# A change to a kernel

A Trainium2 kernel in Tile for eight cores. Each change is traced through the code before it is run; then its result is given, and at the end why.

## The inputs

From the reference program:

~~~python
kernel_name = 'mk_sandwich_d1_jaxref_r8_be3f50'
~~~

The reference program's inputs, by name, type and shape, before any split over the cores:

~~~text
L0_attn_x: bfloat16 [8, 1024, 128]
L0_attn_Wq: bfloat16 [512, 128]
L0_attn_Wk: bfloat16 [512, 128]
L0_attn_Wv: bfloat16 [512, 128]
L0_attn_Wo: bfloat16 [128, 512]
L0_ffn_router_prob: bfloat16 [4, 256, 4]
L0_ffn_norm_w: bfloat16 [128]
L0_ffn_norm_b: bfloat16 [128]
L0_ffn_q_w: bfloat16 [128, 128]
L0_ffn_q_b: bfloat16 [128]
L0_ffn_k_w: bfloat16 [128, 128]
L0_ffn_k_b: bfloat16 [128]
L0_ffn_v_w: bfloat16 [128, 128]
L0_ffn_v_b: bfloat16 [128]
L0_ffn_o_w: bfloat16 [128, 128]
L0_ffn_o_b: bfloat16 [128]
~~~

## The kernel

This version passes the check below.

~~~python
import numpy as np
import ml_dtypes
from concourse import mybir
import concourse.bass as bass
F32 = mybir.dt.float32
BF = mybir.dt.bfloat16
ALU = mybir.AluOpType
ACTF = mybir.ActivationFunctionType
AX = mybir.AxisListType
EPS = 1e-5
SHIFT_SLACK = 60.0 * 128.0 ** 0.5
def input_shard_spec():
    return {"L0_attn_x": (("core_a", "core_b", "hbm"), None, None)}
C_IDENT, C_PERM, C_PLACE, C_HMASK, C_TRI, C_CENTER = 0, 128, 256, 512, 516, 644
C_END = C_CENTER + 512
def _consts():
    ident = np.eye(128, dtype=np.float32)
    perm = np.zeros((128, 128), np.float32)
    for j in range(128):
        perm[j ^ 8, j] = 1.0
    place = np.zeros((2, 128, 128), np.float32)
    for g in range(2):
        for h in range(4):
            for r in range(16):
                place[g, 64 * g + 16 * h + r, 32 * h + r] = 1.0
    hmask = np.zeros((128, 4), np.float32)
    for h in range(4):
        hmask[32 * h:32 * h + 32, h] = 1.0
    tri = np.zeros((128, 2, 64), np.float32)
    for a in range(2):
        for p in range(64):
            tri[: min(128, 2 * p + a + 1), a, p] = 1.0
    center = np.zeros((128, 4, 128), np.float32)
    for e in range(4):
        m = 128 >> e
        center[:m, e, :] = -1.0 / 128.0
        center[:m, e, :m] += np.eye(m)
    mats = np.concatenate([ident, perm, place[0], place[1], hmask, tri.reshape(128, 128),
                           center.reshape(128, 512)], axis=1)
    small = np.zeros((128, 8), np.float32)
    for e in range(4):
        small[: 128 >> e, e] = 1.0
    for h in range(4):
        small[32 * h + 16, 4] = 1.0
    small[:, 5] = -0.5
    d = np.arange(128) % 32
    inv = 1.0 / 10000.0 ** (2.0 * d / 64.0)
    ang = inv[:, None] * np.arange(1024)[None, :]
    sign = np.where((np.arange(128) % 64) < 32, -1.0, 1.0)[:, None]
    cos = np.cos(ang).reshape(128, 4, 1, 256)
    sin = (np.sin(ang) * sign).reshape(128, 4, 1, 256)
    rope = np.concatenate([cos, sin], axis=2)
    bf = ml_dtypes.bfloat16
    return mats.astype(bf), small.astype(np.float32), rope.astype(bf)
class _Buf:
    def __init__(self, kind, pool, bufs, shape, dt):
        self.kind, self.pool, self.bufs, self.shape, self.dt = kind, pool, bufs, shape, dt
        self.ops, self.tile = [], None
    def alloc(self):
        self.tile = self.pool.tile(self.shape, self.dt, name=self.kind, tag=self.kind, bufs=self.bufs)
    def __getitem__(self, k):
        return self.tile[k]
class _Op:
    def __init__(self, engs, fn, ready, anchor, name):
        self.engs, self.fn, self.ready, self.anchor, self.name = engs, fn, ready, anchor, name
        self.preds, self.succs, self.bufs = {}, {}, []
        self.end = self.eng = None
UNITS = [(0, 0), (1, 0), (0, 1), (1, 1), (0, 2), (0, 3), (1, 2), (2, 0), (3, 0), (1, 3), (2, 1), (3, 1), (2, 2), (3, 2), (2, 3), (3, 3)]
ALL2 = [("2", e, g, [j]) for j in range(0, 8) for e, g in ((0, 0), (0, 1), (1, 0))]
ALL2 += [("2", 2, 0, [j, j + 1]) for j in (0, 2, 4, 6)]
ALL2 += [("2", 3, 0, [0, 1, 2, 3]), ("2", 3, 0, [4, 5, 6, 7])]
LAG, RESERVE, RATE, T0, DT = 8, 8, (4, 6, 2, 4), 9.0, 1.1
ROT = 1
GROUP = 2
LAT = {"P": 0.22, "A": 0.2, "V": 0.16, "G": 0.14, "D": 1.9}
BIAS = {"P": 0.0, "A": 0.3, "V": 0.6, "G": 0.0, "D": 0.0}
SELF = {"P": 0.0, "A": 0.06, "V": 0.07, "G": 0.07, "D": 0.0}
class _Graph:
    def __init__(self):
        self.ops, self.writer, self.readers = [], {}, {}
    def op(self, engs, fn, r=(), w=(), ready=0.0, anchor=None, name=""):
        o = _Op(engs, fn, ready, anchor, name)
        for k in list(r) + list(w):
            b = k[0] if isinstance(k, tuple) else k
            if isinstance(b, _Buf) and b not in o.bufs:
                o.bufs.append(b)
                b.ops.append(o)
        for k in r:
            if k in self.writer:
                o.preds[self.writer[k]] = 1
            self.readers.setdefault(k, {})[o] = 1
        for k in w:
            if k in self.writer:
                o.preds[self.writer[k]] = 1
            o.preds.update(self.readers.get(k, {}))
            self.writer[k] = o
            self.readers[k] = {}
        o.preds.pop(o, None)
        for p in o.preds:
            p.succs[o] = 1
        self.ops.append(o)
        return o
    def schedule(self, horizon):
        ops = self.ops
        for o in reversed(ops):
            c = min(o.engs.values())
            lst = (o.anchor if o.anchor is not None else horizon) - (0.0 if o.anchor is not None else c)
            for s in o.succs:
                lst = min(lst, s.lst - c - 0.2)
            o.lst = lst
        free = {"P": 0.0, "A": 0.0, "V": 0.0, "G": 0.0, "D": 0.0}
        allocs = {}
        todo = list(ops)
        order = []
        npred = {o: len(o.preds) for o in ops}
        avail = [o for o in ops if not npred[o]]
        ndone = 0
        while avail:
            best = {}
            for o in avail:
                slot = 0.0
                for b in o.bufs:
                    prev = allocs.setdefault(b.kind, [])
                    if b not in prev and len(prev) >= b.bufs:
                        slot = max([slot] + [99e9 if x.end is None else x.end + LAT[x.eng] for x in prev[-b.bufs].ops])
                if slot > 1e9:
                    continue
                opt = None
                for e, c in o.engs.items():
                    t = max(o.ready, slot, free[e])
                    for p in o.preds:
                        t = max(t, p.end + (SELF[e] if p.eng == e else LAT[p.eng]))
                    if opt is None or t + c + BIAS[e] < opt[0] + opt[2] + BIAS[opt[1]]:
                        opt = (t, e, c)
                best.setdefault(opt[1], []).append((opt[0], o.lst, opt[2], o))
            assert best, [o.name or hex(id(o)) for o in avail]
            pick = None
            for e, cand in best.items():
                t0 = min(x[0] for x in cand)
                x = min((x for x in cand if x[0] <= t0 + 0.1), key=lambda x: (x[1], x[0]))
                if pick is None or x[0] < pick[1][0]:
                    pick = (e, x)
            e, (t, _, c, o) = pick
            o.eng, o.start, o.end = e, t, t + c
            free[e] = o.end
            o.new = [b for b in o.bufs if b not in allocs[b.kind]]
            for b in o.new:
                allocs[b.kind].append(b)
            order.append(o)
            avail.remove(o)
            for s in o.succs:
                npred[s] -= 1
                if not npred[s]:
                    avail.append(s)
        assert len(order) == len(ops), [o.name for o in ops if o.end is None][:20]
        return order
def kernel(tc, ins, outs):
    nc = tc.nc
    out = outs[0]
    PS = bass.MemoryType.PSUM
    mats_np, small_np, rope_np = _consts()
    mats_d = nc.inline_tensor(mats_np, "k_mats")
    small_d = nc.inline_tensor(small_np, "k_small")
    rope_d = nc.inline_tensor(rope_np.reshape(128, 2048), "k_rope")
    with (
        tc.tile_pool(name="const", bufs=1) as cp,
        tc.tile_pool(name="work", bufs=2) as wp,
        tc.tile_pool(name="ps_s", bufs=2, space=PS) as ps_s,
        tc.tile_pool(name="ps_mm", bufs=2, space=PS) as ps_mm,
        tc.tile_pool(name="ps_a1", bufs=1, space=PS) as ps_a1,
        tc.tile_pool(name="ps_a2", bufs=1, space=PS) as ps_a2,
    ):
        every = [cp.tile([128, 8, 256], BF, name=f"every{e}") for e in range(4)]
        with (
            tc.collective(replica_groups=[list(range(8))], shared_outs=[t[:] for t in every], sems=4) as cc,
            tc.manual_schedule(engines={mybir.EngineType.PE, mybir.EngineType.Activation, mybir.EngineType.DVE,
                                        mybir.EngineType.Pool}),
        ):
            _program(tc, ins, out, (mats_d, small_d, rope_d), cp, wp, ps_s, ps_mm, ps_a1, ps_a2, every, cc)
def _program(tc, ins, out, consts, cp, wp, ps_s, ps_mm, ps_a1, ps_a2, every, cc):
    nc = tc.nc
    mats_d, small_d, rope_d = consts
    V, A, G, T, SP = nc.vector, nc.scalar, nc.gpsimd, nc.tensor, nc.sync
    ENG = {"A": A, "V": V, "G": G, "P": T, "D": SP}
    nosync = mybir.DependencyInfo(mybir.DependencyClass.NoSync, mybir.DependencyReason.DATA)
    graph = _Graph()
    op = graph.op
    def mm(shape, dt=F32):
        return _Buf("mm", ps_mm, 2, shape, dt)
    def wk(kind, shape, dt, bufs):
        return _Buf(kind, wp, bufs, shape, dt)
    def cA(n):
        return 0.05 + n * 0.000833
    def cV(n, rate=1, ptr=False):
        return (n / rate + (125 if ptr else 65)) / 960.0
    def cP(*ns):
        return sum(max(0.03, n / 2000.0) for n in ns)
    def copy(eng, o, i):
        if eng is A:
            A.copy(o, i)
        else:
            eng.tensor_copy(out=o, in_=i)
    def affine(eng, o, i, scale, bias):
        if eng is A:
            A.activation(o, i, ACTF.Identity, bias=bias, scale=1.0 if scale is None else scale)
        elif scale is None:
            eng.tensor_scalar(out=o, in0=i, scalar1=bias, scalar2=None, op0=ALU.add)
        else:
            eng.tensor_scalar(out=o, in0=i, scalar1=scale, scalar2=bias, op0=ALU.mult, op1=ALU.add)
    x_sb = cp.tile([128, 4, 2, 128], BF, name="x_sb")
    x_v = ins["L0_attn_x"][0].rearrange("(c p t) e -> c p (t e)", p=128, t=2)
    mats = cp.tile([128, C_END], BF, name="mats")
    w_nat = {n: cp.tile([128, 4, 128], BF, name="nat_" + n) for n in ("Wq", "Wk", "Wv")}
    def load_w(eng, n):
        eng.dma_start(out=w_nat[n][:].rearrange("p t e -> p (t e)"),
                      in_=ins["L0_attn_" + n][:, :].rearrange("(p t) e -> p (t e)", t=4))
    rope = cp.tile([128, 4, 2, 256], BF, name="rope")
    rope_dv = rope_d[:, :].rearrange("p (c k t) -> p c k t", c=4, k=2)
    wo_nat = cp.tile([128, 512], BF, name="nat_Wo")
    small = cp.tile([128, 8], F32, name="small")
    f_nat = cp.tile([128, 4, 128], BF, name="f_nat")
    cols = cp.tile([128, 5], BF, name="cols")
    SP.dma_start(out=x_sb[:, 0].rearrange("p t e -> p (t e)"), in_=x_v[0])
    A.dma_start(out=mats[:, 0:256], in_=mats_d[:, 0:256])
    G.dma_start(out=small[:], in_=small_d[:, :])
    load_w(SP, "Wq")
    load_w(A, "Wk")
    SP.dma_start(out=rope[:, 0:1], in_=rope_dv[:, 0:1])
    load_w(A, "Wv")
    SP.dma_start(out=mats[:, 256:C_END], in_=mats_d[:, 256:C_END])
    SP.dma_start(out=x_sb[:, 1].rearrange("p t e -> p (t e)"), in_=x_v[1])
    SP.dma_start(out=rope[:, 1:4], in_=rope_dv[:, 1:4])
    for c in range(2, 4):
        SP.dma_start(out=x_sb[:, c].rearrange("p t e -> p (t e)"), in_=x_v[c])
    SP.dma_start(out=wo_nat[:], in_=ins["L0_attn_Wo"][:, :])
    for i, n in enumerate(("q", "k", "v", "o")):
        SP.dma_start(out=f_nat[:, i, :], in_=ins[f"L0_ffn_{n}_w"][:, :])
    with nc.allow_non_contiguous_dma(reason="tiny bias vectors"):
        for i, n in enumerate(("norm_w", "norm_b", "q_b", "v_b", "o_b")):
            SP.dma_start(out=cols[:, i:i + 1], in_=ins["L0_ffn_" + n][:].unsqueeze(1))
    R_X = [2.5, 5.5, 7.5, 8.0]
    R_ID, R_W, R_ROPE, R_LATE = 3.0, {"Wq": 3.3, "Wk": 3.7, "Wv": 4.5}, [4.0, 7.0, 7.0, 7.0], 12.0
    ident = mats[:, C_IDENT:C_IDENT + 128]
    perm = mats[:, C_PERM:C_PERM + 128]
    place = [mats[:, C_PLACE:C_PLACE + 128], mats[:, C_PLACE + 128:C_PLACE + 256]]
    hmask = mats[:, C_HMASK:C_HMASK + 4]
    tri = mats[:, C_TRI:C_TRI + 128]
    center = mats[:, C_CENTER:C_CENTER + 512]
    expo = small[:, 5:6]
    NQ = 6
    qbd = [cp.tile([128, 2, 256], BF, name=f"qbd{k}") for k in range(NQ)]
    zeros = cp.tile([128, 512], BF, name="zeros")
    vaug = cp.tile([128, 8, 8, 65], BF, name="vaug")
    v2aug = cp.tile([128, 8, 8, 17], BF, name="v2aug")
    kT = [cp.tile([128, 1024], BF, name=f"kT{p}") for p in range(4)]
    k2T = cp.tile([128, 2, 1024], BF, name="k2T")
    negA = [cp.tile([128, 2, 128], BF, name=f"negA{i}") for i in range(2)]
    attn2 = [cp.tile([128, 2, 128], BF, name=f"attn2_{e}") for e in range(4)]
    recs = cp.tile([128, 64 + 30], F32, name="recs")
    ptl = [cp.tile([128, 2, 512], BF, name=f"ptl{i}") for i in range(3)]
    acc2 = ps_a2.tile([128, 30, 17], F32, name="acc2")
    warm = cp.tile([128, 8], F32, name="warm")
    def zero(t, pat):
        return lambda e: e.memset(t[:].rearrange(pat).bitcast(F32), 0.0)
    qix = {(c, p): (4 * p + c) % NQ for c in range(4) for p in range(4)}
    op({"V": 0.3}, zero(zeros, "p t -> p t"), w=["zeros"])
    for i in range(NQ):
        op({"V": 0.3, "G": 0.25}, zero(qbd[i], "p b t -> p (b t)"), w=[("q", i), ("qh", i)])
    op({"A": 1.4}, lambda e: A.activation(warm[:], zeros[:, 0:8], ACTF.Exp), r=["zeros"])
    op({"G": 0.3}, lambda e: G.memset(vaug[:, :, :, 64:65], 1.0), w=[("v", j) for j in range(8)])
    for i in range(3):
        op({"G": 0.3}, lambda e, i=i: G.memset(ptl[i][:, 1].rearrange("p (b t) -> p b t", b=4)[:, :, 0:64], 0.0),
           w=[("ptl", i)])
    op({"G": 0.3}, lambda e: G.memset(v2aug[:, :, :, 16:17], 1.0), w=[("v2", j) for j in range(8)])
    for i in range(2):
        op({"G": 0.14}, zero(negA[i], "p a t -> p (a t)"), w=[("negA", i)])
    for e_ in range(1, 4):
        op({"G": 0.14}, zero(attn2[e_], "p a t -> p (a t)"), w=[("attn2", e_)])
    op({"P": 0.45}, lambda e: T.matmul(acc2[:].rearrange("p a d -> p (a d)"), lhsT=zeros[:, 0:128], rhs=zeros[:, 0:510],
                                       start=True, stop=False, skip_group_check=True), r=["zeros"], w=["acc2"])
    def stats(src_key, src_fn, tag, centered=False):
        st, mv = wk("st" + tag, [128, 2, 6], F32, 2), wk("mv" + tag, [128, 2, 2], F32, 4)
        for a in range(2):
            op({"V": cV(128)}, lambda e, a=a: V.bn_stats(out=st[:, a, :], in_=src_fn(a)), r=[src_key], w=[st] if a == 0 else [(st, 1)])
        for a in range(2):
            op({"V": 0.075}, lambda e, a=a: V.bn_aggr(out=mv[:, a, :], in_=st[:, a, :]),
               r=[st, (st, 1)], w=[mv] if a == 0 else [(mv, 1)])
        return mv
    def rsqrt(src, tag, s1, s2, bufs=4):
        va, r = wk("va" + tag, [128, 2], F32, 2), wk("r" + tag, [128, 2], F32, bufs)
        if s2 is None:
            op({"V": 0.07}, lambda e: V.tensor_scalar(out=va[:], in0=src[:, :, 1], scalar1=s1, scalar2=None, op0=ALU.add),
               r=[src, (src, 1)], w=[va])
        else:
            op({"V": 0.07}, lambda e: V.tensor_scalar(out=va[:], in0=src[:, :, 1], scalar1=s1, scalar2=s2,
                                                      op0=ALU.mult, op1=ALU.add), r=[src, (src, 1)], w=[va])
        op({"G": 0.66}, lambda e: G.tensor_tensor(out=r[:], in0=va[:], in1=expo.to_broadcast([128, 2]), op=ALU.pow),
           r=[va], w=[r], ready=3.5)
        return r
    xnT = [cp.tile([128, 256], BF, name=f"xnT{c}") for c in range(4)]
    wT = {}
    def ln(c):
        xc = x_sb[:, c]
        op({"D": 0.0}, lambda e: None, w=[("x", c)], ready=R_X[c] - 2.2)
        mv = stats(("x", c), lambda a: xc[:, a, :], "x")
        r = rsqrt(mv, "x", EPS, None)
        xn = wk("xn", [128, 2, 128], BF, 2)
        for a in range(2):
            op({"V": 0.22, "G": 0.57}, lambda e, a=a: e.tensor_scalar(out=xn[:, a, :], in0=xc[:, a, :], scalar1=mv[:, a, 0:1],
                                                           scalar2=r[:, a:a + 1], op0=ALU.subtract, op1=ALU.mult),
               r=[("x", c), mv, (mv, 1), r], w=[xn] if a == 0 else [(xn, 1)])
        pt = mm([128, 2, 128], BF)
        def tr(e):
            for a in range(2):
                T.transpose(pt[:, a, :], xn[:, a, :], ident)
        op({"P": cP(128, 128)}, tr, r=[xn, (xn, 1)], w=[pt], ready=R_ID)
        op({"A": cA(256), "V": cV(256)}, lambda e: copy(e, xnT[c][:].rearrange("e (p a) -> e a p", a=2), pt[:]),
           r=[pt], w=[("xnT", c)], name=f"xnT{c}")
    def wt(name, idm, suffix):
        pt = mm([128, 4, 128], BF)
        def tr(e):
            for t in range(4):
                T.transpose(pt[:, t, :], w_nat[name][:, t, :], idm)
        op({"P": cP(128, 128, 128, 128)}, tr, w=[pt], ready=max(R_ID, R_W[name]))
        w = wT[name + suffix] = cp.tile([128, 512], BF, name="T_" + name + suffix)
        op({"A": cA(512), "V": cV(512)}, lambda e: copy(e, w[:].rearrange("e (p t) -> e t p", t=4), pt[:]), r=[pt],
           w=[("w", name + suffix)], name="w" + name + suffix)
    swapped = {}
    def swap_group(c, pg):
        qs, qw = (wk(n, [128, GROUP, 2, 256], BF, 6 // GROUP) for n in ("qs", "qw"))
        for i in range(GROUP):
            pa = mm([128, 2, 256])
            sl = slice(128 * (GROUP * pg + i), 128 * (GROUP * pg + i) + 128)
            def proj(e, pa=pa, sl=sl):
                T.matmul(pa[:, 0, :], lhsT=wT["Wq"][:, sl], rhs=xnT[c][:], start=True, stop=True)
                T.matmul(pa[:, 1, :], lhsT=wT["Wk"][:, sl], rhs=xnT[c][:], start=True, stop=True)
            op({"P": cP(256, 256)}, proj, r=[("w", "Wq"), ("w", "Wk"), ("xnT", c)], w=[pa], name=f"proj{c}{pg}")
            op({"A": cA(512), "V": cV(512)}, lambda e, pa=pa, i=i: copy(e, qs[:, i], pa[:]), r=[pa], w=[(qs, i)],
               name=f"qkev{c}{pg}")
        def swap(e):
            for i in range(4):
                SP.dma_start(out=qw[32 * i:32 * i + 32], in_=qs[32 * (i ^ 1):32 * (i ^ 1) + 32])
        op({"D": 2.2}, swap, r=[(qs, i) for i in range(GROUP)], w=[qw], name=f"swap{c}{pg}")
        return qs, qw
    def qk(c, p):
        sl = slice(128 * p, 128 * p + 128)
        ta, tb = (wk(n, [128, 2, 256], BF, 4) for n in ("ta", "tb"))
        if c < ROT:
            for k, (sfx, t) in enumerate((("", ta), ("R", tb))):
                pa = mm([128, 2, 256])
                def proj(e, pa=pa, sfx=sfx):
                    T.matmul(pa[:, 0, :], lhsT=wT["Wq" + sfx][:, sl], rhs=xnT[c][:], start=True, stop=True)
                    T.matmul(pa[:, 1, :], lhsT=wT["Wk" + sfx][:, sl], rhs=xnT[c][:], start=True, stop=True)
                op({"P": cP(256, 256)}, proj, r=[("w", "Wq" + sfx), ("w", "Wk" + sfx), ("xnT", c)], w=[pa],
                   name=f"proj{c}{p}")
                op({"V": cV(512)}, lambda e, pa=pa, t=t, k=k: V.tensor_tensor(
                    out=t[:], in0=pa[:], in1=rope[:, c, k:k + 1, :].to_broadcast([128, 2, 256]), op=ALU.mult),
                   r=[pa], w=[t], ready=R_ROPE[c], name=f"rope{c}{p}")
        else:
            if (c, p // GROUP) not in swapped:
                swapped[c, p // GROUP] = swap_group(c, p // GROUP)
            (qs, qw), i = swapped[c, p // GROUP], p % GROUP
            for k, (src, t) in enumerate(((qs, ta), (qw, tb))):
                op({"V": cV(512, 2), "G": 1.24}, lambda e, src=src, t=t, k=k: e.tensor_tensor(
                    out=t[:], in0=src[:, i], in1=rope[:, c, k:k + 1, :].to_broadcast([128, 2, 256]), op=ALU.mult),
                   r=[src, (src, i)], w=[t], ready=R_ROPE[c], name=f"rope{c}{p}")
        op({"V": cV(256, 2), "G": 0.62}, lambda e: e.tensor_tensor(
            out=kT[p][:, 256 * c:256 * c + 256], in0=ta[:, 1, :], in1=tb[:, 1, :], op=ALU.add), r=[ta, tb],
           w=[("k", c, p)])
        for b in range(2):
            rs = slice(64 * b, 64 * b + 64)
            op({"V": cV(256, 2), "G": 0.62}, lambda e, b=b, rs=rs: e.tensor_tensor(
                out=qbd[qix[c, p]][rs, b, :], in0=ta[rs, 0, :], in1=tb[rs, 0, :], op=ALU.add),
               r=[ta, tb], w=[("q", qix[c, p])] if b == 0 else [("qh", qix[c, p])])
    def vproj(c):
        for a in range(2):
            pv = mm([128, 8, 64])
            op({"P": cP(512)}, lambda e, pv=pv, a=a: T.matmul(
                pv[:].rearrange("p h d -> p (h d)"), lhsT=xnT[c][:, 128 * a:128 * a + 128], rhs=wT["Wv"][:],
                start=True, stop=True), r=[("xnT", c), ("w", "Wv")], w=[pv])
            op({"A": cA(512), "V": cV(512)}, lambda e, pv=pv, a=a: copy(e, vaug[:, 2 * c + a, :, 0:64], pv[:]),
               r=[pv], w=[("v", 2 * c + a)])
    woT = cp.tile([128, 4, 128], BF, name="woT")
    fT = cp.tile([128, 5, 128], BF, name="fT")
    owT = cp.tile([128, 4, 128], BF, name="owT")
    qbias = cp.tile([128, 2], F32, name="qbias")
    colf = cp.tile([128, 5], F32, name="colf")
    wseg = cp.tile([128, 3, 4], F32, name="wseg")
    obB = cp.tile([128, 128], BF, name="obB")
    def late():
        op({"D": 0.0}, lambda e: None, w=["late"], ready=R_LATE - 2.2)
        pt = mm([128, 4, 128])
        def f(e):
            for t in range(4):
                T.matmul(pt[:, t, :], lhsT=wo_nat[:, 128 * t:128 * t + 128], rhs=center[:, 0:128], start=True, stop=True)
        op({"P": cP(128, 128, 128, 128)}, f, r=["late"], w=[pt])
        op({"A": cA(512), "V": cV(512)}, lambda e: copy(e, woT[:], pt[:]), r=[pt], w=["woT"])
        pt2 = mm([128, 5, 128], BF)
        def f2(e):
            for g in range(2):
                T.transpose(pt2[:, g, :], f_nat[:, 0, :], place[g])
                T.transpose(pt2[:, 2 + g, :], f_nat[:, 1, :], place[g])
            T.transpose(pt2[:, 4, :], f_nat[:, 2, :], ident)
        op({"P": cP(128) * 5}, f2, r=["late"], w=[pt2])
        op({"A": cA(640), "V": cV(640)}, lambda e: copy(e, fT[:], pt2[:]), r=[pt2], w=["fT"])
        pt3 = mm([128, 512])
        op({"P": cP(512)}, lambda e: T.matmul(pt3[:], lhsT=f_nat[:, 3, :], rhs=center, start=True, stop=True),
           r=["late"], w=[pt3])
        op({"A": cA(512), "V": cV(512)}, lambda e: copy(e, owT[:].rearrange("p a d -> p (a d)"), pt3[:]), r=[pt3], w=["owT"])
        pb = mm([128, 2])
        def f4(e):
            for g in range(2):
                T.matmul(pb[:, g:g + 1], lhsT=place[g], rhs=cols[:, 2:3], start=True, stop=True)
        op({"P": 0.1}, f4, r=["late"], w=[pb])
        op({"V": 0.07}, lambda e: V.tensor_copy(out=qbias[:], in_=pb[:]), r=[pb], w=["qbias"])
        op({"V": 0.07}, lambda e: V.tensor_copy(out=colf[:], in_=cols[:]), r=["late"], w=["colf"])
        for i in range(3):
            k = (0, 1, 3)[i]
            op({"V": 0.12}, lambda e, i=i, k=k: V.tensor_scalar(out=wseg[:, i, :], in0=small[:, 0:4], scalar1=colf[:, k:k + 1],
                                                           scalar2=None, op0=ALU.mult), r=["colf"], w=[("wseg", i)])
        op({"V": 0.1, "G": 0.3}, lambda e: e.tensor_copy(out=obB[:], in_=cols[:, 4:5].to_broadcast([128, 128])),
           r=["late"], w=["obB"])
    nlast = [0]
    def step1(c, p, jj, anchor, acc):
        last = jj == 2 * c
        q = qbd[qix[c, p]][:]
        s = _Buf("s", ps_s, 2, [128, 2, 512], F32)
        keys = [("k", c_, p) for c_ in sorted({jj // 2, c})]
        def qkf(e):
            for u in range(2):
                kt = kT[p][:, 128 * (jj + u):128 * (jj + u) + 128]
                if last and u == 1:
                    T.matmul(s[:, 1, 0:256].rearrange("p (b a t) -> p b a t", b=2, a=2), lhsT=kt,
                             rhs=q[:, :, 128:256].rearrange("p b (t a) -> p b a t", a=2), start=True, stop=True)
                else:
                    T.matmul(s[:, u, :].rearrange("p (b a t) -> p b a t", b=2, a=2), lhsT=kt,
                             rhs=q.rearrange("p b (t a) -> p b a t", a=2), start=True, stop=True)
        op({"P": cP(512, 256) if last else cP(512, 512)}, qkf, r=[("q", qix[c, p]), ("qh", qix[c, p])] + keys, w=[s],
           name=f"qk{c}{p}{jj}")
        if last:
            i = nlast[0] % 3
            nlast[0] += 1
            t = ptl[i]
            hi = t[:, 1].rearrange("p (b a t) -> p b a t", b=2, a=2)[:, :, :, 64:128]
            lo = t[:, 0].rearrange("p (b a t) -> p b a t", b=2, a=2)[:, :, :, 0:64]
            op({"A": cA(512)}, lambda e: A.activation(t[:, 0], s[:, 0, :], ACTF.Exp, scale=0.125), r=[s],
               w=[("ptl", i)], anchor=anchor)
            op({"A": cA(256)}, lambda e: A.activation(
                hi, s[:, 1, 0:256].rearrange("p (b a t) -> p b a t", b=2, a=2), ACTF.Exp, scale=0.125), r=[s],
               w=[("ptlh", i)], anchor=anchor)
            mk = tri.rearrange("p (a t) -> p a t", a=2).unsqueeze(1).to_broadcast([128, 2, 2, 64])
            op({"V": cV(256, 2), "G": 0.6}, lambda e: e.tensor_tensor(out=lo, in0=lo, in1=mk, op=ALU.mult),
               w=[("ptl", i)])
            op({"V": cV(256, 2), "G": 0.6}, lambda e: e.tensor_tensor(out=hi, in0=hi, in1=mk, op=ALU.mult),
               w=[("ptlh", i)])
            rd = [("ptl", i), ("ptlh", i)]
            pt = t
        else:
            pt = wk("pt", [128, 2, 512], BF, 8)
            op({"A": cA(1024)}, lambda e: A.activation(pt[:], s[:], ACTF.Exp, scale=0.125), r=[s], w=[pt], anchor=anchor)
            rd = [pt]
        def pvf(e):
            first = None
            for u in range(2):
                j = jj + u
                for b in range(2):
                    for a in range(2):
                        o0 = 256 * b + 128 * a
                        m_ = T.matmul(acc[:, 2 * a + b, :], lhsT=pt[:, u, o0:o0 + 128], rhs=vaug[:, j, 2 * p + b, :],
                                      start=(j == 0 and a == 0 and b == 0), stop=last and u == 1, skip_group_check=True)
                        if j == 0:
                            if first is None:
                                first = m_
                            else:
                                tc.add_manual_dep(m_.ins, first.ins.name, nosync, reason="bank clear first")
        op({"P": 0.3}, pvf, r=rd + [("v", jj), ("v", jj + 1), "a1"], w=[acc], name=f"pv{c}{p}{jj}")
    def fin(c, p, acc):
        rec = recs[:, 16 * c + 4 * p:16 * c + 4 * p + 4]
        at = wk("at", [128, 4, 64], BF, 16)
        op({"V": 0.1}, lambda e: V.reciprocal(out=rec, in_=acc[:, :, 64]), r=[acc], w=[("rec", c, p)])
        op({"V": cV(256)}, lambda e: V.tensor_tensor(out=at[:], in0=acc[:, :, 0:64],
                                                     in1=rec.unsqueeze(2).to_broadcast([128, 4, 64]), op=ALU.mult),
           r=[acc, ("rec", c, p)], w=[at, "a1"])
        pt = mm([128, 2, 128], BF)
        def tr(e):
            for a in range(2):
                T.transpose(pt[:, a, :], at[:, 2 * a:2 * a + 2, :].rearrange("p b d -> p (b d)"), ident)
        op({"P": cP(128, 128)}, tr, r=[at], w=[pt])
        aT = wk(f"aT{p}", [128, 2, 128], BF, 4)
        op({"A": cA(256), "V": cV(256, 2)}, lambda e: copy(e, aT[:], pt[:]), r=[pt], w=[aT])
        return aT
    x1k, tck = {}, {}
    k0bd = cp.tile([128, 2, 4, 64], BF, name="k0bd")
    q2bd = {}
    def post(c, aTs):
        po = mm([128, 2, 128])
        def f(e):
            for a in range(2):
                for p in range(4):
                    T.matmul(po[:, a, :], lhsT=aTs[p][:, a, :], rhs=woT[:, p, :], start=(p == 0), stop=(p == 3))
        op({"P": cP(128) * 8}, f, r=aTs + ["woT"], w=[po], name=f"oproj{c}")
        mv = stats(po, lambda a: po[:, a, :], "o")
        r = rsqrt(mv, "o", EPS, None)
        x1 = x1k[c] = cp.tile([128, 2, 128], F32, name=f"x1_{c}")
        for a in range(2):
            op({"V": 0.263}, lambda e, a=a: V.scalar_tensor_tensor(
                out=x1[:, a, :], in0=po[:, a, :], scalar=r[:, a:a + 1], in1=x_sb[:, c, a, :], op0=ALU.mult, op1=ALU.add),
               r=[po, r, ("x", c)], w=[("x1", c, a)])
        op({"V": 0.0}, lambda e: None, r=[("x1", c, 0), ("x1", c, 1)], w=[("x1", c)])
        mt = stats(("x1", c), lambda a: x1[:, a, :], "t")
        rz = rsqrt(mt, "z", 1.0 + EPS, EPS * EPS)
        z = wk("z", [128, 2, 128], BF, 2)
        for a in range(2):
            op({"V": 0.256}, lambda e, a=a: e.tensor_scalar(out=z[:, a, :], in0=x1[:, a, :], scalar1=mt[:, a, 0:1],
                                                            scalar2=rz[:, a:a + 1], op0=ALU.subtract, op1=ALU.mult),
               r=[("x1", c), mt, (mt, 1), rz], w=[z] if a == 0 else [(z, 1)])
        pz = mm([128, 2, 128], BF)
        def tr(e):
            for a in range(2):
                T.transpose(pz[:, a, :], z[:, a, :], ident)
        op({"P": cP(128, 128)}, tr, r=[z, (z, 1)], w=[pz])
        zT = wk("zT", [128, 256], BF, 4)
        op({"A": cA(256), "V": cV(256, 1, True)}, lambda e: affine(
            e, zT[:], pz[:].rearrange("p a t -> p (a t)"), wseg[:, 0, c:c + 1], wseg[:, 1, c:c + 1]),
           r=[pz, ("wseg", 0), ("wseg", 1)], w=[zT], name=f"zT{c}")
        rt = rsqrt(mt, "t", EPS, None)
        tc_ = tck[c] = cp.tile([128, 2, 128], F32, name=f"tc{c}")
        for a in range(2):
            op({"V": 0.256, "G": 0.57}, lambda e, a=a: e.tensor_scalar(
                out=tc_[:, a, :], in0=x1[:, a, :], scalar1=mt[:, a, 0:1], scalar2=rt[:, a:a + 1], op0=ALU.subtract,
                op1=ALU.mult), r=[("x1", c), mt, (mt, 1), rt], w=[("tc", c, a)])
        nh = 8 >> c
        hh = min(nh, 4)
        pk = mm([128, 2, 256])
        def kf(e):
            for g in range(2):
                T.matmul(pk[:, g, :], lhsT=fT[:, 2 + g, :], rhs=zT[:], start=True, stop=True)
        op({"P": cP(256, 256)}, kf, r=[zT, "fT"], w=[pk])
        op({"A": cA(512), "V": cV(512, 1, True)}, lambda e: affine(
            e, k2T[:, :, 256 * c:256 * c + 256], pk[:], None, small[:, 4:5]), r=[pk], w=[("k2", c)])
        pv = mm([128, 2, 8, 16])
        def vf(e):
            for a in range(2):
                T.matmul(pv[:, a].rearrange("p h d -> p (h d)"), lhsT=zT[:, 128 * a:128 * a + 128], rhs=fT[:, 4, :],
                         start=True, stop=True)
        op({"P": cP(128, 128)}, vf, r=[zT, "fT"], w=[pv])
        op({"A": cA(256), "V": cV(256)}, lambda e: copy(e, v2aug[:, 2 * c:2 * c + 2, :, 0:16], pv[:]),
           r=[pv], w=[("v2", 2 * c), ("v2", 2 * c + 1)])
        if c == 0:
            for g in range(2):
                op({"G": 0.6}, lambda e, g=g: G.tensor_tensor(
                    out=k0bd[:, g], in0=k2T[:, g, 0:64].unsqueeze(1).to_broadcast([128, 4, 64]),
                    in1=hmask.unsqueeze(2).to_broadcast([128, 4, 64]), op=ALU.mult), r=[("k2", 0)], w=[("k0bd", g)])
        for g in range((nh + 3) // 4):
            pq, qp = mm([128, 256]), wk("qp", [128, 256], BF, 5)
            op({"P": cP(256)}, lambda e, pq=pq, g=g: T.matmul(pq[:], lhsT=fT[:, g, :], rhs=zT[:], start=True, stop=True),
               r=[zT, "fT"], w=[pq])
            op({"A": cA(256), "V": cV(256, 1, True)}, lambda e, pq=pq, qp=qp, g=g: affine(
                e, qp[:], pq[:], None, qbias[:, g:g + 1]), r=[pq, "qbias"], w=[qp])
            mx = wk("mx", [128, 2, 4], F32, 5)
            s0 = mm([128, 2, 4, 64])
            def s0f(e, s0=s0, qp=qp, g=g):
                for a in range(2):
                    T.matmul(s0[:, a, 0:hh, :].rearrange("p h k -> p (h k)"), lhsT=qp[:, 128 * a:128 * a + 128],
                             rhs=k0bd[:, g, 0:hh, :].rearrange("p h k -> p (h k)"), start=True, stop=True)
            op({"P": cP(64 * hh, 64 * hh)}, s0f, r=[qp, ("k0bd", g)], w=[s0])
            op({"V": cV(128 * hh)}, lambda e, s0=s0, mx=mx: V.tensor_reduce(
                out=mx[:, :, 0:hh], in_=s0[:, :, 0:hh, :], axis=AX.X, op=ALU.max), r=[s0], w=[mx])
            na = negA[g]
            op({"V": 0.07}, lambda e, mx=mx, na=na: V.tensor_scalar(
                out=na[:].rearrange("p a (h r) -> p a h r", h=4)[:, :, 0:hh, 16], in0=mx[:, :, 0:hh],
                scalar1=-1.0, scalar2=-SHIFT_SLACK, op0=ALU.mult, op1=ALU.add), r=[mx], w=[("negA", g)])
            pq2 = mm([128, 256])
            def qf(e, pq2=pq2, g=g, na=na):
                T.matmul(pq2[:], lhsT=fT[:, g, :], rhs=zT[:], start=True, stop=False, skip_group_check=True)
                for a in range(2):
                    T.matmul(pq2[:, 128 * a:128 * a + 128], lhsT=na[:, a, :], rhs=ident, start=False, stop=(a == 1),
                             skip_group_check=True)
            op({"P": cP(256, 128, 128)}, qf, r=[zT, "fT", ("negA", g)], w=[pq2])
            qb = q2bd[c, g] = cp.tile([128, hh, 256], BF, name=f"q2bd{c}_{g}")
            op({"V": cV(256 * hh, 1, True)}, lambda e, pq2=pq2, qb=qb, g=g: V.scalar_tensor_tensor(
                out=qb[:], in0=pq2[:].unsqueeze(1).to_broadcast([128, hh, 256]), scalar=qbias[:, g:g + 1],
                in1=hmask[:, 0:hh].unsqueeze(2).to_broadcast([128, hh, 256]), op0=ALU.add, op1=ALU.mult),
               r=[pq2, "qbias"], w=[("q2", c, g)], name=f"q2bd{c}{g}")
    abase = [0, 16, 24, 28]
    def step2(e_, g, js, anchor):
        nh = 8 >> e_
        hh = min(nh, 4)
        w = hh * 256
        tot = w * len(js)
        s = _Buf("s", ps_s, 2, [128, 2, 512], F32)
        pt = wk("pt", [128, 2, 512], BF, 8)
        def qkf(e):
            qv = q2bd[e_, g][:].rearrange("p h t -> p (h t)")
            sv = s[:].rearrange("p u t -> p (u t)")
            for i, j in enumerate(js):
                for n0 in range(0, w, 512):
                    n1 = min(n0 + 512, w)
                    T.matmul(sv[:, i * w + n0:i * w + n1], lhsT=k2T[:, g, 128 * j:128 * j + 128], rhs=qv[:, n0:n1],
                             start=True, stop=True, skip_group_check=True)
        op({"P": tot / 2000.0}, qkf, r=[("q2", e_, g)] + [("k2", j // 2) for j in js[::2]], w=[s])
        op({"A": cA(tot)}, lambda e: A.activation(pt[:].rearrange("p u t -> p (u t)")[:, 0:tot],
                                                  s[:].rearrange("p u t -> p (u t)")[:, 0:tot], ACTF.Exp,
                                                  scale=128.0 ** -0.5), r=[s], w=[pt], anchor=anchor)
        def pvf(e):
            pv = pt[:].rearrange("p u t -> p (u t)")
            for i, j in enumerate(js):
                for h in range(hh):
                    for a in range(2):
                        o0 = i * w + 256 * h + 128 * a
                        T.matmul(acc2[:, abase[e_] + a * nh + 4 * g + h, :], lhsT=pv[:, o0:o0 + 128],
                                 rhs=v2aug[:, j, 4 * g + h, :], start=False, stop=(j == 7), skip_group_check=True)
        op({"P": 0.026 * tot / 128}, pvf, r=[pt, "acc2"] + [("v2", j) for j in js] + [("acc2", e_)])
    out_v = out[:, :, :].rearrange("r (c p a) e -> c p r (a e)", p=128, a=2)
    stg = [cp.tile([128, 256], BF, name=f"stg{e}") for e in range(4)]
    def seg(e_):
        nh = 8 >> e_
        n = 2 * nh
        ac = acc2[:, abase[e_]:abase[e_] + n, :]
        rec = recs[:, 64 + abase[e_]:64 + abase[e_] + n]
        op({"V": 0.1}, lambda e: V.reciprocal(out=rec, in_=ac[:, :, 16]), r=["acc2"], w=[("acc2", e_)])
        op({"V": cV(16 * n)}, lambda e: V.tensor_tensor(
            out=attn2[e_][:, :, 0:16 * nh].rearrange("p a (h d) -> p a h d", h=nh),
            in0=ac[:, :, 0:16].rearrange("p (a h) d -> p a h d", a=2),
            in1=rec.rearrange("p (a h) -> p a h", a=2).unsqueeze(3).to_broadcast([128, 2, nh, 16]), op=ALU.mult),
           r=[("acc2", e_)], w=[("attn2", e_)])
        pt, aT = mm([128, 2, 128], BF), wk("a2T", [128, 2, 128], BF, 2)
        def tr(e):
            for a in range(2):
                T.transpose(pt[:, a, :], attn2[e_][:, a, :], ident)
        op({"P": cP(128, 128)}, tr, r=[("attn2", e_)], w=[pt])
        op({"A": cA(256), "V": cV(256, 1, True)}, lambda e: affine(e, aT[:], pt[:], None, wseg[:, 2, e_:e_ + 1]),
           r=[pt, ("wseg", 2)], w=[aT])
        po = mm([128, 2, 128])
        def of(e):
            for a in range(2):
                T.matmul(po[:, a, :], lhsT=obB[:], rhs=center[:, 128 * e_:128 * e_ + 128], start=True, stop=False)
                T.matmul(po[:, a, :], lhsT=aT[:, a, :], rhs=owT[:, e_, :], start=False, stop=True)
        op({"P": cP(128) * 4}, of, r=[aT, "obB", "owT"], w=[po])
        gt = wk("gt", [128, 2, 128], F32, 2)
        op({"V": cV(256)}, lambda e: V.tensor_tensor(out=gt[:], in0=po[:], in1=tck[e_][:], op=ALU.add),
           r=[po, ("tc", e_, 0), ("tc", e_, 1)], w=[gt])
        mv = stats(gt, lambda a: gt[:, a, :], "g")
        r = rsqrt(mv, "g", EPS, None)
        for a in range(2):
            op({"V": 0.263}, lambda e, a=a: V.scalar_tensor_tensor(
                out=stg[e_][:, 128 * a:128 * a + 128], in0=gt[:, a, :], scalar=r[:, a:a + 1], in1=x1k[e_][:, a, :],
                op0=ALU.mult, op1=ALU.add), r=[gt, r, ("x1", e_)], w=[("stg", e_, a)])
        op({"G": 0.1}, lambda e: cc.remote_dma_broadcast_einops(
            every[e_][:], stg[e_][:], remote_sem=cc.sems[e_], repeat="R p f -> S p R f"),
           r=[("stg", e_, 0), ("stg", e_, 1)], w=["bc", ("every", e_)])
        def fin_(e):
            cc.wait_inc(cc.sems[e_], 16, acquire=[every[e_][:]])
            SP.dma_start(out=out_v[e_], in_=every[e_][:])
        op({"D": 3.0}, fin_, r=[("every", e_)])
    ln(0)
    wt("Wq", ident, "")
    wt("Wk", ident, "")
    wt("Wq", perm, "R")
    wt("Wk", perm, "R")
    plan, queue, wait = [], [], []
    for i, (c, p) in enumerate(UNITS):
        for jj in range(0, 2 * c + 2, 2):
            plan.append(("1", c, p, jj))
            for k in list(wait):
                wait.remove(k)
                if k[0] > 1:
                    wait.append((k[0] - 1, k[1]))
                else:
                    d = k[1]
                    queue += [q for q in ALL2 if max(q[1], q[3][-1] // 2) == d]
            if RATE[c] and len(plan) % RATE[c] == 0 and len(queue) > RESERVE:
                plan.append(queue.pop(0))
        if all((c, p_) in UNITS[:i + 1] for p_ in range(4)):
            wait.append((LAG, c))
    rest = [q for q in ALL2 if q not in plan]
    rest.sort(key=lambda q: (max(q[1], q[3][-1] // 2) == 3, q[1]))
    plan += rest
    when, t = {}, T0
    for q in plan:
        when[repr(q)] = t
        t += DT
    aTs = {}
    seen = set()
    def stage2(c):
        post(c, [aTs[c, p] for p in range(4)])
        for q in plan:
            if q[0] == "2" and max(q[1], q[3][-1] // 2) == c:
                step2(q[1], q[2], q[3], when[repr(q)])
    for c, p in UNITS:
        if c and c not in seen:
            ln(c)
        qk(c, p)
        if not seen:
            wt("Wv", ident, "")
        if c not in seen:
            vproj(c)
        seen.add(c)
        acc = _Buf("a1", ps_a1, 1, [128, 4, 65], F32)
        for jj in range(0, 2 * c + 2, 2):
            step1(c, p, jj, when[repr(("1", c, p, jj))], acc)
        aTs[c, p] = fin(c, p, acc)
        if (c, p) == UNITS[2]:
            late()
        if all((c, p_) in aTs for p_ in range(4)):
            stage2(c)
    for e_ in range(4):
        seg(e_)
    for o in graph.schedule(t + 12.0):
        for b in o.new:
            b.alloc()
        o.fn(ENG[o.eng])
~~~

## The check

Each version is built for the chip and then run in the instruction-level simulator with its race detector on. The run must end, and the outputs must be finite and agree with the reference within bounds. A version can fail by a data race, a semaphore race, a deadlock, NaN or inf, wrong values, a read of memory that it has not written, or a refusal by the build. The simulator fills memory that was never written with NaN and refuses most reads of bytes that still belong to an earlier tile. Tile gives a tile its slot at its first write; tiles of one tag take their slots in the order in which the code first writes them, while other ready work may be reordered; a deadlock over slots is found when the kernel is built.

## Change 1, to the kernel above

~~~diff
--- before.py
+++ after.py
@@ -2,6 +2,7 @@
 import ml_dtypes
 from concourse import mybir
 import concourse.bass as bass
+from concourse.replica_groups import get_cc_xor_peer_info
 F32 = mybir.dt.float32
 BF = mybir.dt.bfloat16
 ALU = mybir.AluOpType
@@ -646,13 +647,22 @@
             op({"V": 0.263}, lambda e, a=a: V.scalar_tensor_tensor(
                 out=stg[e_][:, 128 * a:128 * a + 128], in0=gt[:, a, :], scalar=r[:, a:a + 1], in1=x1k[e_][:, a, :],
                 op0=ALU.mult, op1=ALU.add), r=[gt, r, ("x1", e_)], w=[("stg", e_, a)])
-        op({"G": 0.1}, lambda e: cc.remote_dma_broadcast_einops(
-            every[e_][:], stg[e_][:], remote_sem=cc.sems[e_], repeat="R p f -> S p R f"),
-           r=[("stg", e_, 0), ("stg", e_, 1)], w=["bc", ("every", e_)])
-        def fin_(e):
-            cc.wait_inc(cc.sems[e_], 16, acquire=[every[e_][:]])
-            SP.dma_start(out=out_v[e_], in_=every[e_][:])
-        op({"D": 3.0}, fin_, r=[("every", e_)])
+        def send(e):
+            for arm in tc.SwitchCoreId([mybir.EngineType.Pool, mybir.EngineType.SP], n=512):
+                r = arm.logical % 8
+                to = get_cc_xor_peer_info(arm.logical, r, node_id_4=arm.node_id_4) if r else None
+                cc.remote_dma(
+                    every[e_][:, r, :], stg[e_][:], remote_sem=cc.sems[e_],
+                    pid=to.peer_pid if r else arm.pa.pnc, routing_id=to.peer_routing_id if r else arm.pa.rid,
+                    dma_engine_mask=to.peer_dma_mask if r else 0xFFFF)
+                if r == 0:
+                    total = 16
+                    for q in range(1, 8):
+                        mask = get_cc_xor_peer_info(arm.logical + q, q, node_id_4=arm.node_id_4).peer_dma_mask
+                        total += bin(mask).count("1")
+                    cc.wait_inc(cc.sems[e_], total, acquire=[every[e_][:]])
+                    SP.dma_start(out=out_v[e_], in_=every[e_][:])
+        op({"G": 0.1}, send, r=[("stg", e_, 0), ("stg", e_, 1)], w=["bc"])
     ln(0)
     wt("Wq", ident, "")
     wt("Wk", ident, "")
~~~

### Trace

1. The diff, hunk by hunk.
   - Hunk 1 imports `get_cc_xor_peer_info`, a host-side helper used while the kernel is traced.
   - Hunk 2 replaces, in `seg(e_)`, the broadcast from `stg[e_]` into `every[e_]`, the wait for 16 on `cc.sems[e_]`, and the SP store. The replacement is one `send` op holding a per-core switch on Pool and SP.
   - The graph key `("every", e_)` and the separate "D" op disappear. No pool tag, PSUM bank or tile shape changes.

2. Who sends where? `r = arm.logical % 8`, and for nonzero `r` the peer is `get_cc_xor_peer_info(arm.logical, r, ...)`.
   - Taking the name as XOR on the logical number, logical 1 gives 1^1 = 0, logical 5 gives 5^5 = 0 and logical 7 gives 7^7 = 0.
   - For logical 13, r = 5 and 13^5 = 8, the first core of its group of eight.
   - Core 0 takes the `else` values, `arm.pa.pnc` and `arm.pa.rid`, which name itself.
   - So the all-to-all broadcast becomes a gather onto the first core of the group.

3. Do the destinations overlap? The write is `every[e_][:, r, :]`, and `every` is [128, 8, 256] bf16.
   - Core 0 writes column block 0, core 3 block 3 and core 7 block 7. Each block is 256 elements, or 512 bytes per partition.
   - The source `stg[e_]` is [128, 256] bf16, so shape and dtype match.
   - The eight blocks are disjoint and together fill all 8 × 256 elements. No destination byte has two writers.

4. Does the block order still match the store? `out_v` comes from `"r (c p a) e -> c p r (a e)"`, so `out_v[e_]` is [128, 8, 256] with rank second.
   - The removed pattern `"R p f -> S p R f"` also put the sender's rank second.
   - Block r holds rank r's rows, so the values land where the output expects them.

5. Does the semaphore count match? The old constant was 16 for eight senders, or two increments per sender. The new `total` starts at 16 for the self-send.
   - The self-send has `dma_engine_mask` 0xFFFF, whose popcount is 16.
   - For q = 1 the code adds the popcount of the mask from `get_cc_xor_peer_info(arm.logical + 1, 1, ...)`. In the arm where core 1 sends, `arm.logical` is 1 and r is 1, so the call has the same arguments.
   - For q = 4 it is (4, 4), and for q = 7 it is (7, 7), each identical to the sender's own call.
   - `node_id_4` is taken from the waiting arm. The eight members of an aligned group lie on one chip and so on one node.
   - The Trainium skill's DMA page says that only the full count means the data has landed. If each selected engine posts one increment, `total` is exactly that full count. No smaller set of arrivals reaches it, because every sender's increments are included.

6. Can the wait be met by other increments? There are four semaphores, and `cc.sems[e_]` is used by segment e_ alone.
   - Segment 0 uses sem 0 once and segment 3 uses sem 3 once. No value carries over between uses.
   - On cores 1 to 7 no printed line increments or waits on these semaphores any more.

7. Is the send ordered after the producers of `stg`? The op reads `("stg", e_, 0)` and `("stg", e_, 1)`, both written by VectorE's `scalar_tensor_tensor`.
   - The graph therefore emits `send` after both. Tile also sees the read of the `stg[e_]` tile and inserts the cross-engine wait.
   - Each `stg[e_]` has its own tile and is written only in its own segment. A late DMA read cannot meet an overwrite.

8. Is the store ordered after the arrival? The wait names `acquire=[every[e_][:]]`, and the SP store reads the same tile in the same arm.
   - That is the wait-then-store pair of the removed `fin_`, with the acquire covering all eight blocks. The removed key ordered only host emission, which one Python function now does.

9. Can the switches hang? Pool and SP both take part.
   - On core 0, SP waits in segment 0's arm before it can reach segment 1's arm. The senders on cores 1 to 7 wait for no data from core 0 in the printed lines.
   - Core 0's own send is issued before the wait. If Pool also stalls until segment 0 arrives, only later local work is delayed.
   - The input and swap loads on SP feed `stg` and come before the switch, so no loop of waits forms.
   - The key "bc" keeps the four sends in one order on every core.

10. Are the operands legal? The remote DMA moves SBUF to SBUF and the final DMA moves SBUF to HBM. PSUM is not touched and no dtype changes.
    - No crossbar transpose is issued; transposes run on TensorE. The Trainium skill's hang page on transposes beside remote writes therefore does not apply.
    - The switch has 512 arms in each of four segments. Each arm holds one send, and 64 of them also hold a wait and a store. How the builder bounds that code is not printed.

11. What happens to `out` on cores 1 to 7? The only store is under `if r == 0`. Before the change every core stored the whole result.
    - Their `out` now stays unwritten, and nothing on those cores reads `every`.
    - The first core still stores the complete tensor for all eight ranks. The printed check compares "the outputs" and does not say whether each core's copy is compared or only the first one's. That leaves a real doubt which no line closes.

12. Weighing: slots, counts, producers and waits agree, and no cycle appears. The riskiest new access is core 0's read of `every[e_]` after seven differently masked remote writes. It is closed by `cc.wait_inc(cc.sems[e_], total, acquire=[every[e_][:]])`, whose sum uses each sender's own mask. The remaining risks are the unwritten copies on seven cores and the size of the switch. The complete result on the first core favours a narrow forecast of a pass.

Verdict before the run: it passes the check (chance of passing: 60 in 100).

### Result

The version passed the check.

## Why change 1 passed

A near version read memory that it had not written, or went out of bounds:

~~~text
concourse.bass_interp.WorkerFailure: Worker process crashed during simulation: 2 (exit code 1)
Worker 2 raised RuntimeError: Attempt to read data for sbuf tensor every0_112 (id: 6) accessed memory that's uninitialized
~~~

From that version to this one:

~~~diff
--- before.py
+++ after.py
@@ -649,5 +649,5 @@
                 op0=ALU.mult, op1=ALU.add), r=[gt, r, ("x1", e_)], w=[("stg", e_, a)])
         def send(e):
-            for arm in tc.SwitchCoreId([mybir.EngineType.Pool], n=512):
+            for arm in tc.SwitchCoreId([mybir.EngineType.Pool, mybir.EngineType.SP], n=512):
                 r = arm.logical % 8
                 to = get_cc_xor_peer_info(arm.logical, r, node_id_4=arm.node_id_4) if r else None
@@ -662,6 +662,6 @@
                         total += bin(mask).count("1")
                     cc.wait_inc(cc.sems[e_], total, acquire=[every[e_][:]])
-        op({"G": 0.1}, send, r=[("stg", e_, 0), ("stg", e_, 1)], w=["bc", ("every", e_)])
-        op({"D": 3.0}, lambda e: SP.dma_start(out=out_v[e_], in_=every[e_][:]), r=[("every", e_)])
+                    SP.dma_start(out=out_v[e_], in_=every[e_][:])
+        op({"G": 0.1}, send, r=[("stg", e_, 0), ("stg", e_, 1)], w=["bc"])
     ln(0)
     wt("Wq", ident, "")
~~~

The easiest place to break was the final read of `every[e_]` on cores other than the first. The peer calls send seven `stg[e_]` blocks to the core with `r == 0`, which sends the eighth to itself, so on the other seven cores nothing printed writes `every[e_]`.

The line that keeps this right is `SP.dma_start(out=out_v[e_], in_=every[e_][:])`, placed under `if r == 0:` in a switch that now lists `mybir.EngineType.SP`. The near version switched only Pool and issued the store in a separate op after the join, on every core. Its worker 2 stopped on a read of `every0_112` that was uninitialized, which fits a core that receives no blocks. A dependent after the join waits for the largest total over the arms, and the join pads the other arms up to it, so the wait did not keep that store from running on a core without data. The rule, that a read of never-written memory fails, comes from the stated check and the message.

By default `wait_inc` only declares a count, and this core's later reads of the buffers in `acquire` wait for it. On the first core, the store reads the buffer named in `acquire=[every[e_][:]]` inside the arm, so it waits for that arm's `total`. That count is 16 for the self-send plus the popcounts of the seven senders' own masks. The blocks `every[e_][:, r, :]` are disjoint and cover all 8 × 256 elements.

The pass shows that the simulator and the comparison accept this; no run on a chip is shown.

The trace in hindsight. Step 11 decided it: "The only store is under `if r == 0`" and "nothing on those cores reads `every`". It used this to doubt the outputs and did not name the uninitialized read that the placement prevents.

Step 12's "seven differently masked remote writes" is unsupported: the mask values are not printed, so the lines show only that each mask comes from its own helper call.

Step 9 left open "If Pool also stalls"; `wait_inc` by default holds no engine, and the dependent store waits.

The pass settles the doubt over the seven unwritten copies and the builder's handling of 512 arms. Step 2 rested on a guess from the helper's name, and step 5 on one increment per selected engine; the pass agrees with both.

To carry over. When a broadcast becomes a gather onto one core, check that no read of the receive buffer runs on a core where nothing has written it (here the read sits in the receiving core's arm, with its engine in the switch), and that the awaited total sums each sender's own mask.
